# A change to a kernel

A Trainium2 kernel in Tile for eight cores. Each change is traced through the code before it is run; then its result is given, and at the end why.

## The inputs

From the reference program:

~~~python
kernel_name = 'mk_metaformer_d1_conv_nchw512_r4_4e329b'
~~~

The reference program's inputs, by name, type and shape, before any split over the cores:

~~~text
x: bfloat16 [4, 128, 32, 32]
L0_conv_w_scale1: bfloat16 [32, 128, 1, 1]
L0_conv_gn1_g: bfloat16 [32]
L0_conv_gn1_b: bfloat16 [32]
L0_conv_w_cata: bfloat16 [9, 32, 3, 3]
L0_conv_w_catb: bfloat16 [9, 32, 3, 3]
L0_conv_w_catc: bfloat16 [9, 32, 3, 3]
L0_conv_w_catd: bfloat16 [9, 32, 3, 3]
L0_conv_w_scale2: bfloat16 [32, 160, 1, 1]
L0_conv_gn2_g: bfloat16 [32]
L0_conv_gn2_b: bfloat16 [32]
L0_conv_w_scale3: bfloat16 [128, 32, 1, 1]
L0_conv_gn3_g: bfloat16 [128]
L0_conv_gn3_b: bfloat16 [128]
L0_ffn_gate_w: bfloat16 [8, 128]
L0_ffn_w1: bfloat16 [8, 512, 128]
L0_ffn_b1: bfloat16 [8, 512]
L0_ffn_w2: bfloat16 [8, 128, 512]
L0_ffn_b2: bfloat16 [8, 128]
~~~

## The kernel

This version passes the check below.

~~~python
import contextlib
import numpy as np
import ml_dtypes
import concourse.bass as bass
import concourse.tile as tile
from concourse import mybir
from concourse.libnrt import (
    PhysicalAddress,
    get_dma_mask_from_physical,
    logical_to_physical_core_id,
)
BF = mybir.dt.bfloat16
F32 = mybir.dt.float32
AF = mybir.ActivationFunctionType
OP = mybir.AluOpType
AX = mybir.AxisListType
DILS = (1, 4, 8, 12)
GROUPS = [list(range(8))]
def input_shard_spec():
    return {"x": (("core_a", "core_b"), None, None, None)}
def _bf(a):
    return np.ascontiguousarray(a).astype(ml_dtypes.bfloat16)
def _const_a():
    p = np.arange(128)
    g1 = (p[:, None] % 32 == p[None, :] % 32) / 1024.0
    g2 = (p[:, None] // 4 == p[None, :] // 4) / 1024.0
    g3 = (p[:, None] // 4 == p[None, :] // 4) / 8.0
    segm = np.broadcast_to((np.arange(32) % 8 != 0) * 1.0, (128, 32))
    tiles = (p[:, None] // 32 == np.arange(4)[None, :]) * 1.0
    return _bf(np.concatenate([np.eye(128), g1, g2, g3, segm, tiles], axis=1))
def _const_w():
    ewc = np.zeros((36, 4, 4, 4, 9))
    for d in range(4):
        for k in range(9):
            for b in range(4):
                ewc[9 * d + k, b, d, b, k] = 1.0
    ew2 = np.zeros((36, 4, 32, 4))
    for o in range(32):
        for b in range(4):
            ew2[o, b, o, b] = 1.0
    return _bf(np.concatenate([ewc.reshape(36, 576), ew2.reshape(36, 512)], axis=1))
def _const_m():
    q = np.eye(128).reshape(128, 4, 32)
    z = np.zeros((128, 32))
    bm = (np.arange(128)[:, None] % 4 == np.arange(4)[None, :]) * 1.0
    return _bf(
        np.stack(
            [
                np.concatenate([q[:, 0], q[:, 1], z, z, q[:, 2], q[:, 3], bm], axis=1),
                np.concatenate([q[:, 2], q[:, 3], q[:, 0], q[:, 1], z, z, bm[:, ::-1]], axis=1),
            ]
        )
    )
def _win(t, i, j, d):
    slot = 4 + (i - 1) * (4 if d == 1 else d // 4)
    c = 12 + (j - 1) * d
    return t[:, slot, c : c + 32, :].rearrange("p c r -> p (c r)")
def kernel(tc, ins, outs):
    nc = tc.nc
    with (
        tc.sbuf_pool(name="sb", bufs=1) as sb,
        tc.psum_pool(name="ps", bufs=1) as ps,
    ):
        gath = sb.tile([128, 4, 8, 128], BF, name="gath")
        yx = sb.tile([128, 130], F32, name="yx")
        with (
            tc.manual_schedule(
                engines={
                    mybir.EngineType.PE,
                    mybir.EngineType.Activation,
                    mybir.EngineType.DVE,
                    mybir.EngineType.Pool,
                }
            ),
            contextlib.ExitStack() as stack,
        ):
            def collective():
                return stack.enter_context(
                    tc.collective(replica_groups=GROUPS, shared_outs=[gath[:], yx[:]], sems=5)
                )
            _body(tc, nc, ins, outs[0], sb, ps, gath, yx, collective)
def _arms(tc):
    for arm in tc.SwitchCoreId([mybir.EngineType.Pool]):
        rank = arm.logical % 8
        base = arm.logical - rank
        def route(r):
            phys = logical_to_physical_core_id(base + r, arm.node_id_4)
            pa = PhysicalAddress.from_phys(phys)
            return pa.pnc, pa.rid, get_dma_mask_from_physical(arm.pa.phys, phys)
        def mask_between(r, s):
            a = logical_to_physical_core_id(base + r, arm.node_id_4)
            b = logical_to_physical_core_id(base + s, arm.node_id_4)
            return get_dma_mask_from_physical(a, b)
        yield rank, route, mask_between
def _body(tc, nc, ins, out, sb, ps, gath, yx, collective):
    env = {}
    with tc.psum_pool(name="pp", bufs=1) as pp:
        _conv(tc, nc, ins, sb, ps, pp, yx, collective, env)
    with tc.psum_pool(name="p3", bufs=1, reuse_waits="tile") as p3:
        _experts(tc, nc, out, sb, ps, p3, gath, **env)
def _conv(tc, nc, ins, sb, ps, pp, yx, collective, env):
    V, S, G, T = nc.vector, nc.scalar, nc.gpsimd, nc.tensor
    ca_d = nc.inline_tensor(_const_a(), name="kca")
    cw_d = nc.inline_tensor(_const_w(), name="kcw")
    cm_d = nc.inline_tensor(_const_m(), name="kcm")
    x0 = ins["x"][0]
    def bank(shape, name, dt=F32):
        return pp.tile(shape, dt, name=name, tag="b", bufs=7)
    def small(shape, name, dt=F32):
        return ps.tile(shape, dt, name=name, tag="sm", bufs=1)
    def st(shape, name, dt=BF):
        return sb.tile(shape, dt, name=name)
    xw = st([128, 2, 512], "xw")
    xo = st([128, 512], "xo")
    ca = st([128, 548], "ca")
    cw = st([36, 1088], "cw")
    mk = st([128, 196], "mk")
    w1c = st([32, 128], "w1c")
    wc = st([36, 288], "wc")
    w2c = st([32, 160], "w2c")
    w3c = st([128, 32], "w3c")
    prm = [st([128, 1], "prm%d" % q) for q in range(6)]
    w1s = st([128, 8, 4, 128], "w1s")
    w2T = st([128, 4, 8, 128], "w2T")
    gw = st([8, 128], "gw")
    b2c = st([8, 128], "b2c")
    rep8 = st([8, 128], "rep8")
    b2r = st([128, 128], "b2r")
    b2s = st([128, 4, 128], "b2s")
    b1s = st([128, 8, 4], "b1s")
    xdw = st([128, 9, 56, 4], "xdw")
    tb = st([128, 512], "tb")
    combb = st([128, 4, 32], "combb")
    eps2 = st([128, 2], "eps2", F32)
    gm = st([128, 6], "gm", F32)
    zb = st([128, 6], "zb", F32)
    st0 = st([128, 5], "st0", F32)
    rs3 = st([128, 5], "rs3", F32)
    wz = st([128, 1], "wz")
    ones = st([128, 128], "ones")
    center = st([128, 128], "center")
    onef = st([128, 128], "onef", F32)
    V.memset(wz[:], 0.0)
    S.preload_act_table_set("natural_log_exp_and_others")
    nc.sync.dma_start(
        out=xw[:, 0, :].rearrange("p (r c) -> p r c", r=16), in_=x0[:, 0:16, :]
    )
    S.dma_start(out=xw[:, 1, :].rearrange("p (r c) -> p r c", r=16), in_=x0[:, 16:32, :])
    nc.sync.dma_start(out=ca[:], in_=ca_d[:, :])
    S.dma_start(out=w1c[:], in_=ins["L0_conv_w_scale1"][:, :, 0, 0])
    S.dma_start(out=cw[:], in_=cw_d[:, :])
    def load_w1(e0, n):
        nc.sync.dma_start(
            out=w1s[:, e0 : e0 + n],
            in_=ins["L0_ffn_w1"][e0 : e0 + n].rearrange("e (p j) d -> p e j d", j=4),
        )
    load_w1(0, 2)
    for q, n in enumerate("abcd"):
        nc.sync.dma_start(
            out=wc[9 * q : 9 * q + 9, :],
            in_=ins["L0_conv_w_cat" + n][:, :, :, :].rearrange("k c i j -> k (c i j)"),
        )
    nc.sync.dma_start(out=w2c[:], in_=ins["L0_conv_w_scale2"][:, :, 0, 0])
    load_w1(2, 2)
    nc.sync.dma_start(out=w3c[:], in_=ins["L0_conv_w_scale3"][:, :, 0, 0])
    pid = nc.sync.partition_id()
    half = nc.sync.snap(pid % 2)
    nc.sync.dma_start(out=mk[:], in_=cm_d[bass.ds(half, 1), :, :].rearrange("a p i -> (a p) i"))
    G.memset(center[:], -1.0 / 128)
    G.affine_select(
        out=center[:],
        in_=center[:],
        compare_op=OP.not_equal,
        fill=1.0 - 1.0 / 128,
        base=0,
        pattern=[[-1, 128]],
        channel_multiplier=1,
    )
    V.memset(ones[:], 1.0 / 128)
    def param(eng, q, n):
        src = ins["L0_conv_" + n][:]
        if q < 4:
            dims = [[0, 4], [1, 32], [1, 1]] if q < 2 else [[1, 32], [0, 4], [1, 1]]
            src = bass.AP(src.tensor, src.offset, dims)
        else:
            src = src.unsqueeze(1)
        eng.dma_start(out=prm[q][:], in_=src)
    param(G, 0, "gn1_g")
    param(G, 1, "gn1_b")
    G.dma_start(out=b1s[:], in_=ins["L0_ffn_b1"][:, :].rearrange("e (p j) -> p e j", j=4))
    load_w1(4, 4)
    nc.sync.dma_start_transpose(
        out=w2T[:].rearrange("p j e d -> p j (e d)"), in_=ins["L0_ffn_w2"][:, :, :].rearrange("e d h -> (e d) h")
    )
    param(nc.sync, 2, "gn2_g")
    param(nc.sync, 3, "gn2_b")
    param(nc.sync, 4, "gn3_g")
    param(nc.sync, 5, "gn3_b")
    G.dma_start(out=gw[:], in_=ins["L0_ffn_gate_w"][:, :])
    for t in range(4):
        nc.sync.dma_start(
            out=xo[:, 128 * t : 128 * t + 128].rearrange("p (r c) -> p r c", r=4),
            in_=x0[:, bass.ds(half * (28 - 8 * t) + 4 * t, 4), :],
        )
    nc.sync.dma_start(out=b2c[:], in_=ins["L0_ffn_b2"][:, :])
    V.memset(eps2[:, 0:1], 0.0)
    V.memset(eps2[:, 1:2], 1e-5)
    V.memset(zb[:], 0.0)
    V.memset(onef[:], 1.0)
    V.memset(st0[:, 2:3], 2e-5)
    V.memset(rs3[:], 0.0)
    V.memset(xdw[:, :, 0:12, :], 0.0)
    V.memset(xdw[:, :, 44:56, :], 0.0)
    V.memset(tb[96:128, :], 1.0)
    V.memset(combb[:], 0.0)
    ident = ca[:, 0:128]
    segm = ca[:, 512:544]
    ident8 = ca[0:8, 0:8]
    bm = mk[:, 192:196]
    ewc = cw[:, 0:576].rearrange("p (b n) -> p b n", b=4)
    ew2 = cw[:, 576:1088].rearrange("p (b n) -> p b n", b=4)
    gs = st([128, 3, 128], "gs", F32)
    w1m = st([128, 8, 4, 128], "w1m")
    w3r = st([128, 32, 4], "w3r")
    bmf = st([128, 4], "bmf", F32)
    def affine(q):
        V.tensor_copy(gm[:, 2 * q : 2 * q + 1], prm[2 * q][:])
        V.tensor_copy(zb[:, 2 * q + 1 : 2 * q + 2], prm[2 * q + 1][:])
    def sub_w1(*es):
        for e in es:
            G.tensor_sub(
                w1m[:, e, :, 0:127], w1s[:, e, :, 0:127], w1s[:, e, :, 127:128].to_broadcast([128, 4, 127])
            )
    sub_w1(0, 1)
    G.tensor_copy(w1m[:, :, :, 127:128], b1s[:].unsqueeze(3))
    sub_w1(2, 3, 4)
    G.tensor_copy(w3r[:], w3c[:].unsqueeze(2).to_broadcast([128, 32, 4]))
    w1t = st([128, 32], "w1t")
    w1h = st([128, 32], "w1h")
    w1l = st([128, 32], "w1l")
    wcd = st([128, 9, 144], "wcd")
    w2b = st([128, 5, 128], "w2b")
    w3t = st([128, 4, 128], "w3t")
    gwt = st([128, 8], "gwt")
    w1T = st([128, 8, 4, 128], "w1T")
    todo = [0, 1, 2, 3, 4, 5, 7, 6]
    def copy(eng, o, i):
        (V.tensor_copy if eng == "V" else S.copy)(o, i)
    def fill_pe():
        e = todo.pop(0)
        wq = bank([128, 4, 128], "wq", BF)
        for j in range(4):
            T.transpose(wq[:, j, :], w1m[:, e, j, :], ident)
        return lambda eng: copy(eng, w1T[:, e].rearrange("d c (m j) -> d j (c m)", j=4), wq[:])
    def fill(engs):
        for eng in engs:
            fill_pe()(eng)
    def prep_wc(g):
        wq = bank([128, 512], "wq")
        for u in range(3):
            a = wc[:, 3 * g + u : 3 * g + u + 1]
            lt = bass.AP(a.tensor, a.offset, [list(a.ap[0]), [9, 32]])
            for b in range(4):
                T.matmul(
                    wq[32 * b : 32 * b + 32, 144 * u : 144 * u + 144],
                    lhsT=lt,
                    rhs=ewc[:, b, :],
                    start=True,
                    stop=True,
                    tile_position=(0, 32 * b),
                )
        return lambda eng: copy(eng, wcd[:, 3 * g : 3 * g + 3, :].rearrange("p t n -> p (t n)"), wq[:, 0:432])
    def prep_w2(q0, n):
        wq = bank([128, 512], "wq")
        for u in range(n):
            for b in range(4):
                T.matmul(
                    wq[32 * b : 32 * b + 32, 128 * u : 128 * u + 128],
                    lhsT=w2c[:, 32 * (q0 + u) : 32 * (q0 + u) + 32],
                    rhs=ew2[0:32, b, :],
                    start=True,
                    stop=True,
                    tile_position=(0, 32 * b),
                )
        return lambda eng: copy(eng, w2b[:, q0 : q0 + n, :].rearrange("p q n -> p (q n)"), wq[:, 0 : 128 * n])
    def warm(n, cols, name, wp=None):
        wp = bank([128, 512], name) if wp is None else wp
        for _ in range(n):
            T.matmul(
                wp[:, 0:cols],
                lhsT=wz[:].to_broadcast([128, 128]),
                rhs=wz[:].to_broadcast([128, cols]),
                start=True,
                stop=True,
            )
        return wp
    def rms(q, gp, meanwhile=None):
        ab = st([128, 6], "ab%d" % q, F32)
        gv = ab[:, 4:6]
        if q < 2:
            V.tensor_add(gv, gp[:], eps2[:])
            mean = gv[:, 0:1]
        else:
            V.tensor_reduce(gv[:, 1:2], gp[:, 1:5], AX.X, OP.add)
            mean = gp[:, 0:1]
        V.scalar_tensor_tensor(ab[:, 2:3], mean, mean, gv[:, 1:2], OP.mult, OP.subtract, reverse1=True)
        S.activation(ab[:, 2:3], ab[:, 2:3], AF.Ln)
        S.activation(ab[:, 3:4], ab[:, 2:3], AF.Exp, scale=-0.5)
        V.scalar_tensor_tensor(
            gm[:, 2 * q + 1 : 2 * q + 2], mean, -1.0, gm[:, 2 * q : 2 * q + 1], OP.mult, OP.mult
        )
        if meanwhile:
            meanwhile()
        V.scalar_tensor_tensor(
            ab[:, 0:2], gm[:, 2 * q : 2 * q + 2], ab[:, 3:4], zb[:, 2 * q : 2 * q + 2], OP.mult, OP.add
        )
        return ab[:, 0:1], ab[:, 1:2]
    def group_sum(gp, q, parts):
        for i, (l, r) in enumerate(parts):
            T.matmul(gp[:], lhsT=l, rhs=r, start=i == 0, stop=i == len(parts) - 1)
    warm(5, 512, "wp0")
    xc = [bank([128, 256], "xc%d" % q) for q in range(4)]
    for q in range(4):
        T.matmul(
            xc[q][:], lhsT=center[:], rhs=xw[:, q // 2, 256 * (q % 2) : 256 * (q % 2) + 256], start=True, stop=True
        )
    p1 = small([128, 2, 32], "p1")
    T.matmul(p1[:, 0, :], lhsT=w1c[:], rhs=ca[0:32, 0:32], start=True, stop=True)
    V.tensor_copy(w1t[:], p1[:, 0, :])
    warm(2, 256, "wp1")
    T.matmul(p1[:, 1, :], lhsT=center[:], rhs=w1t[:], start=True, stop=True)
    V.tensor_copy(w1h[:], p1[:, 1, :])
    V.tensor_sub(w1l[:], p1[:, 1, :], w1h[:])
    V.tensor_copy(gs[:].rearrange("p a c -> p (a c)"), ca[:, 128:512])
    V.tensor_copy(rep8[:].rearrange("p (i e) -> p i e", i=16), ident8.unsqueeze(1).to_broadcast([8, 16, 8]))
    sq = st([128, 2, 512], "sq")
    zr = bank([128, 256], "zr")[:]
    var = bank([128, 256], "var")[:]
    for q in range(4):
        S.activation(sq[:, q // 2, 256 * (q % 2) : 256 * (q % 2) + 256], xc[q][:], AF.Square)
    for q in range(4):
        T.matmul(
            var[32 * q : 32 * q + 32, :],
            lhsT=ones[:, 0:32],
            rhs=sq[:, q // 2, 256 * (q % 2) : 256 * (q % 2) + 256],
            start=True,
            stop=True,
            tile_position=(0, 32 * q),
        )
    for q in range(4):
        for u, w in enumerate((w1h, w1l)):
            T.matmul(
                zr[32 * q : 32 * q + 32, :],
                lhsT=w[:],
                rhs=xw[:, q // 2, 256 * (q % 2) : 256 * (q % 2) + 256],
                start=u == 0,
                stop=u == 1,
                tile_position=(0, 32 * q),
            )
    rstd = st([128, 256], "rstd", F32)
    S.activation(rstd[:], var, AF.Ln, bias=1e-6)
    S.activation(rstd[:], rstd[:], AF.Exp, scale=-0.5)
    zs = st([128, 256], "zs", F32)
    st1 = st([128, 2], "st1", F32)
    V.tensor_tensor_reduce(zs[:], zr, rstd[:], 1.0, 0.0, OP.mult, OP.add, accum_out=st1[:, 0:1])
    zq = st([128, 256], "zq", F32)
    affine(0)
    gp1 = small([128, 2], "gp1")
    S.activation(zq[:], zs[:], AF.Square, accum_out=st1[:, 1:2])
    ev_wc = [prep_wc(g) for g in range(3)]
    ev_wc[0]("S")
    ev_wc[1]("V")
    group_sum(gp1, 0, [(gs[:, 0, :], st1[:])])
    ev_w2 = prep_w2(0, 3)
    ev_w3 = prep_w2(3, 2)
    ab1 = rms(0, gp1)
    xd = st([128, 256], "xd")
    S.activation(xd[:], zs[:], AF.Relu, bias=ab1[1], scale=ab1[0])
    ev_wc[2]("V")
    ev_w3("V")
    ev_w2("S")
    warm(6, 512, "wp3")
    zw = [bank([128, 512], "zw%d" % s) for s in range(3)]
    edges = (8, 16, 28)
    cuts = []
    for b in range(4):
        i = 0
        while i < 28:
            rho = 4 * b - 12 + i
            if rho < 0:
                q, r, l = 2 + (16 + rho) // 8, (16 + rho) % 8, 64 + 32 * ((16 + rho) // 8)
            elif rho < 16:
                q, r, l = rho // 8, rho % 8, 32 * (rho // 8)
            else:
                q, r, l = 2 + (rho - 16) // 8, (rho - 16) % 8, 128 + 32 * ((rho - 16) // 8)
            n = min(8 - r, 28 - i)
            n = min(n, min(e for e in edges if e > i) - i)
            cuts.append((b, i, n, r, l))
            i += n
    cuts.sort(key=lambda c: ((c[1] - 8) % 28, c[0]))
    for b, i, n, r, l in cuts:
        k = 0 if i < 8 else 1 if i < 16 else 2
        T.matmul(
            zw[k][32 * b : 32 * b + 32, (i - 8 * k) * 32 : (i - 8 * k + n) * 32],
            lhsT=mk[:, l : l + 32],
            rhs=xd[:, 32 * r : 32 * (r + n)],
            start=True,
            stop=True,
            tile_position=(0, 32 * b),
        )
    def put(eng, slot, n, src):
        copy(eng, xdw[:, slot : slot + n, 12:44, :], src.rearrange("p (g r c) -> p g c r", g=n, c=32))
    put("S", 3, 2, zw[1][:, 0:256])
    put("V", 5, 1, zw[2][:, 0:128])
    copy("V", xdw[:, 8, 12:44, 3:4], zw[2][:, 0:32].rearrange("p (r c) -> p c r", c=32))
    put("S", 0, 1, zw[1][:, 96:224])
    copy("S", xdw[:, 8, 12:44, 0:3], zw[1][:, 160:256].rearrange("p (r c) -> p c r", c=32))
    put("V", 6, 2, zw[2][:, 128:384])
    put("S", 1, 2, zw[0][:, 0:256])
    lg = [small([128, 2, 36], "lg0"), bank([128, 2, 36], "lg1")]
    Y = bank([128, 128], "Y")
    lgv = [a[:].rearrange("p d (b k) -> p (d b) k", b=4) for a in lg]
    mx = st([128, 16], "mx", F32)
    ls = st([128, 16, 9], "ls", F32)
    ex = st([128, 16, 9], "ex", F32)
    sm = st([128, 16], "smx", F32)
    rs = st([128, 16], "rs", F32)
    E = st([128, 36, 4], "E")
    Gs = st([128, 36, 128], "Gs")
    P = st([128, 36, 128], "P")
    order = [4, 1, 8, 12]
    widx = [1, 0, 2, 3]
    def logits(u):
        for tap in range(9):
            T.matmul(
                lg[u // 2][:, u % 2, :],
                lhsT=_win(xdw, tap // 3, tap % 3, order[u]),
                rhs=wcd[:, tap, 36 * widx[u] : 36 * widx[u] + 36],
                start=tap == 0,
                stop=tap == 8,
            )
    def proj(j):
        g = bank([128, 4, 128], "g")
        for f in range(4 * j, 4 * j + 4):
            u, tap = divmod(f, 9)
            T.matmul(
                g[:, f % 4, :],
                lhsT=_win(xdw, tap // 3, tap % 3, order[u]),
                rhs=w2b[:, 1 + widx[u], :],
                start=True,
                stop=True,
            )
        return g[:]
    def soft1(u0, n):
        r = slice(4 * u0, 4 * (u0 + n))
        V.tensor_reduce(mx[:, r], lgv[u0 // 2], AX.X, OP.max)
        V.tensor_sub(ls[:, r], lgv[u0 // 2], mx[:, r].unsqueeze(2).to_broadcast([128, 4 * n, 9]))
    def soft2(u0, n):
        r = slice(4 * u0, 4 * (u0 + n))
        S.activation(ex[:, r], ls[:, r], AF.Exp)
    def soft3(u0, n):
        r = slice(4 * u0, 4 * (u0 + n))
        V.tensor_reduce(sm[:, r], ex[:, r], AX.X, OP.add)
        V.reciprocal(rs[:, r], sm[:, r])
        V.tensor_mul(
            E[:, 9 * u0 : 9 * (u0 + n)].rearrange("p (d k) b -> p d b k", k=9),
            ex[:, r].rearrange("p (d b) k -> p d b k", b=4),
            rs[:, r].rearrange("p (d b) -> p d b", b=4).unsqueeze(3).to_broadcast([128, n, 4, 9]),
        )
    def prod(j, src=None, eng=V, a=0, n=4):
        k = slice(4 * j + a, 4 * j + a + n)
        src = Gs[:, k] if src is None else src
        eng.tensor_mul(
            P[:, k].rearrange("p k (o b) -> p k o b", b=4),
            src.rearrange("p k (o b) -> p k o b", b=4),
            E[:, k].unsqueeze(2).to_broadcast([128, n, 32, 4]),
        )
    def accum(*js):
        for j in js:
            for k in range(4 * j, 4 * j + 4):
                T.matmul(Y[:], lhsT=P[:, k, :], rhs=ident, start=False, stop=k == 27)
    def evac(j, g):
        S.copy(Gs[:, 4 * j : 4 * j + 4, :], g)
    def soft1a(u0, n):
        r = slice(4 * u0, 4 * (u0 + n))
        V.tensor_reduce(mx[:, r], lgv[u0 // 2], AX.X, OP.max)
    def soft1b(u0, n):
        r = slice(4 * u0, 4 * (u0 + n))
        V.tensor_sub(ls[:, r], lgv[u0 // 2], mx[:, r].unsqueeze(2).to_broadcast([128, 4 * n, 9]))
    def soft3a(u0, n):
        r = slice(4 * u0, 4 * (u0 + n))
        V.tensor_reduce(sm[:, r], ex[:, r], AX.X, OP.add)
    def soft3b(u0, n):
        r = slice(4 * u0, 4 * (u0 + n))
        V.reciprocal(rs[:, r], sm[:, r])
    def soft3c(u0, n):
        r = slice(4 * u0, 4 * (u0 + n))
        V.tensor_mul(
            E[:, 9 * u0 : 9 * (u0 + n)].rearrange("p (d k) b -> p d b k", k=9),
            ex[:, r].rearrange("p (d b) k -> p d b k", b=4),
            rs[:, r].rearrange("p (d b) -> p d b", b=4).unsqueeze(3).to_broadcast([128, n, 4, 9]),
        )
    logits(0)
    logits(1)
    g0 = proj(0)
    logits(2)
    logits(3)
    S.copy(Gs[:, 0:2, :], g0[:, 0:2, :])
    V.tensor_copy(bmf[:], bm)
    soft1a(0, 2)
    soft1b(0, 2)
    soft2(0, 2)
    S.copy(Gs[:, 2:4, :], g0[:, 2:4, :])
    soft1a(2, 2)
    soft3a(0, 2)
    soft1b(2, 2)
    soft3b(0, 2)
    soft3c(0, 2)
    g1 = proj(1)
    S.copy(Gs[:, 4:6, :], g1[:, 0:2, :])
    soft2(2, 2)
    S.copy(Gs[:, 6:8, :], g1[:, 2:4, :])
    T.matmul(Y[:], lhsT=w2b[:, 0, :], rhs=_win(xdw, 1, 1, 1), start=True, stop=False)
    evac(2, proj(2))
    evac(3, proj(3))
    evac(4, proj(4))
    g8 = proj(8)
    evac(5, proj(5))
    evac(6, proj(6))
    g7 = proj(7)
    prod(0, eng=G)
    soft3a(2, 2)
    soft3b(2, 2)
    prod(1)
    soft3c(2, 2)
    prod(2, eng=G)
    prod(3, eng=G, n=3)
    cc = collective()
    sub_w1(5)
    prod(8, g8)
    prod(4)
    prod(3, a=3, n=1)
    prod(5)
    prod(7, g7)
    prod(6)
    w3g = st([128, 128], "w3g", F32)
    gwh = st([128, 2, 8], "gwh")
    wq3 = small([128, 512], "wq3")
    T.matmul(wq3[:, 0:128], lhsT=w3r[:].rearrange("p o b -> p (o b)"), rhs=ident, start=True, stop=True)
    T.matmul(wq3[:, 128:136], lhsT=gw[:], rhs=ident8, start=True, stop=True)
    T.matmul(wq3[:, 256:384], lhsT=w3r[:].rearrange("p o b -> p (o b)"), rhs=ca[:, 384:512], start=True, stop=True)
    for b in range(4):
        S.mul(w3t[:, b, :], wq3[:, 0:128], bmf[:, b : b + 1])
    S.mul(w3g[:], wq3[:, 256:384], 1.0 / 512)
    S.copy(gwt[:], wq3[:, 128:136])
    accum(1, 0, 8, 4, 2, 5, 7, 3, 6)
    affine(1)
    V.tensor_sub(
        w1m[:, 7, :, 0:127], w1s[:, 7, :, 0:127], w1s[:, 7, :, 127:128].to_broadcast([128, 4, 127])
    )
    ysb = st([128, 130], "ysb", F32)
    ysq = st([128, 128], "ysq")
    S.activation(ysq[:], Y[:], AF.Square, accum_out=ysb[:, 129:130])
    V.tensor_tensor_reduce(ysb[:, 0:128], Y[:], onef[:], 1.0, 0.0, OP.mult, OP.add, accum_out=ysb[:, 128:129])
    for rank, route, _ in _arms(tc):
        pnc, rid, mask = route(rank ^ 1)
        cc.remote_dma(yx[:], ysb[:], remote_sem=cc.sems[0], pid=pnc, routing_id=rid, dma_engine_mask=mask)
        cc.wait_inc(cc.sems[0], bin(mask).count("1"), acquire=[yx[:]])
    fill("VS")
    sub_w1(6)
    fill("V")
    gp2 = small([128, 2], "gp2")
    T.matmul(gp2[:], lhsT=gs[:, 1, :], rhs=ysb[:, 128:130], start=True, stop=False)
    fill("SS")
    T.matmul(gp2[:], lhsT=gs[:, 1, :], rhs=yx[:, 128:130], start=False, stop=True)
    ab2 = rms(1, gp2)
    y2 = st([128, 2, 128], "y2")
    yt = st([128, 128], "yt")
    gq = bank([128, 136], "gq")
    T.matmul(gq[:, 0:8], lhsT=center[:], rhs=gwt[:], start=True, stop=True)
    wp9 = warm(2, 512, "wp9")
    late = [fill_pe() for _ in range(3)]
    warm(2, 512, "", wp9)
    z3o = bank([128, 512], "z3o")
    z3 = [bank([128, 256], "z3%d" % h) for h in range(2)]
    sq3 = st([128, 2, 256], "sq3")
    st3 = st([128, 6], "st3", F32)
    mv3 = st0[:, 0:2]
    S.activation(y2[:, 1, :], yx[:, 0:128], AF.Relu, bias=ab2[1], scale=ab2[0])
    V.tensor_scalar(yt[:], ysb[:, 0:128], ab2[0], ab2[1], OP.mult, OP.add)
    V.tensor_scalar_max(y2[:, 0, :], yt[:], 0.0)
    affine(2)
    V.tensor_reduce(rs3[:, 0:1], y2[:, 0, :], AX.X, OP.add)
    for b in range(4):
        T.matmul(z3o[:, 128 * b : 128 * b + 128], lhsT=w3t[:, b, :], rhs=y2[:, 1, :], start=True, stop=True)
    for b in range(4):
        T.matmul(
            z3[b // 2][:, 128 * (b % 2) : 128 * (b % 2) + 128],
            lhsT=w3t[:, b, :],
            rhs=y2[:, 0, :],
            start=True,
            stop=True,
        )
    T.matmul(gq[:, 8:136], lhsT=rep8[:], rhs=b2c[:], start=True, stop=True)
    V.bn_stats(st3[:], z3o[:])
    V.bn_aggr(mv3, st3[:])
    V.scalar_tensor_tensor(mv3[:, 1:2], mv3[:, 0:1], mv3[:, 0:1], mv3[:, 1:2], OP.mult, OP.add)
    late.pop()("S")
    for h in range(2):
        S.activation(sq3[:, h, :], z3[h][:], AF.Square, scale=2.0**0.5 / 32, accum_out=st0[:, h + 3 : h + 4])
    V.tensor_copy(gwh[:, 0, :], gq[:, 0:8])
    V.tensor_sub(gwh[:, 1, :], gq[:, 0:8], gwh[:, 0, :])
    V.tensor_copy(b2r[:], gq[:, 8:136])
    G.tensor_mul(
        b2s[:], b2r[:].unsqueeze(1).to_broadcast([128, 4, 128]), ca[:, 544:548].unsqueeze(2).to_broadcast([128, 4, 128])
    )
    gp3 = small([128, 8], "gp3")
    T.matmul(gp3[:, 0:5], lhsT=w3g[:], rhs=rs3[:], start=True, stop=False)
    warm(3, 512, "", wp9)
    T.matmul(gp3[:, 0:5], lhsT=gs[:, 2, :], rhs=st0[:], start=False, stop=True)
    warm(2, 512, "wpa")
    for f in late:
        f("S")
    ab3 = rms(2, gp3)
    assert not todo
    x1 = st([128, 512], "x1", F32)
    r3b = st([128, 512], "r3b")
    r3t = st([128, 256], "r3t")
    sq2 = st([128, 512], "sq2")
    xcs = st([128, 512], "xcs", F32)
    ln2 = st([128, 1], "ln2", F32)
    r0 = st([128, 1], "r0")
    e3 = st([128, 3], "e3", F32)
    mh = st([128, 3], "mh", F32)
    r13 = st([128, 3], "r13")
    V.memset(mh[:], -0.5)
    xc2 = [bank([128, 128], "xc20"), bank([128, 384], "xc21")]
    var0 = bank([128, 1], "var0")
    lp = small([128, 4, 8], "lp")
    hv = [slice(256 * h, 256 * h + 256) for h in range(2)]
    f = {n: st([128, 4, 8], "r_" + n, F32) for n in ("m8", "gt", "eq", "cn", "dl", "th")}
    m8, gt, eq, cn, dl, th = (f[n] for n in ("m8", "gt", "eq", "cn", "dl", "th"))
    c0 = st([128, 4], "c0", F32)
    mm = st([128, 4], "mm", F32)
    comb = st([128, 4, 8], "comb", F32)
    tk = [slice(128 * t, 128 * t + 128) for t in range(4)]
    part = (slice(0, 128), slice(128, 512))
    for i in range(2):
        T.matmul(xc2[i][:], lhsT=center[:], rhs=xo[:, part[i]], start=True, stop=False)
    T.matmul(
        lp[:].rearrange("p t e -> p (t e)"),
        lhsT=wz[:].to_broadcast([128, 128]),
        rhs=wz[:].to_broadcast([128, 32]),
        start=True,
        stop=False,
    )
    for t in range(4):
        for u in range(2):
            T.matmul(lp[:, t, :], lhsT=xo[:, tk[t]], rhs=gwh[:, u, :], start=False, stop=False)
    warm(2, 512, "wp4")
    def by_rows(a):
        return a.rearrange("p (b r c) -> p b c r", b=2, r=4)
    def by_rows1(a):
        return a.rearrange("p (r c) -> p c r", r=4)
    def by_cols1(a):
        return a.rearrange("p (c r) -> p c r", r=4)
    def by_cols(a):
        return a.rearrange("p (b c r) -> p b c r", b=2, r=4)
    for t in range(2):
        S.activation(
            by_rows1(r3b[:, tk[t]]), by_cols1(z3[0][:, tk[t]]), AF.Relu, bias=ab3[1], scale=ab3[0]
        )
    V.tensor_scalar(by_rows(r3t[:]), by_cols(z3[1][:]), ab3[0], ab3[1], OP.mult, OP.add)
    V.tensor_scalar_max(r3b[:, hv[1]], r3t[:], 0.0)
    for i in range(2):
        T.matmul(xc2[i][:], lhsT=center[:], rhs=r3b[:, part[i]], start=False, stop=True)
    S.activation(sq2[:, tk[0]], xc2[0][:], AF.Square)
    T.matmul(var0[:], lhsT=sq2[:, tk[0]], rhs=ones[:, 0:1], start=True, stop=True)
    for t in range(4):
        for u in range(2):
            T.matmul(lp[:, t, :], lhsT=r3b[:, tk[t]], rhs=gwh[:, u, :], start=False, stop=t + u == 4)
    V.tensor_copy(xcs[:, tk[0]], xc2[0][:])
    V.tensor_copy(xcs[:, part[1]], xc2[1][:])
    G.tensor_mul(sq2[:, part[1]], xcs[:, part[1]], xcs[:, part[1]])
    S.activation(ln2[:], var0[:], AF.Ln, bias=1e-5)
    S.activation(r0[:], ln2[:], AF.Exp, scale=-0.5)
    S.preload_act_table_set("gelu_and_others")
    warm(1, 512, "wp5")
    rb0 = bank([128, 128], "rb0")
    T.matmul(rb0[:], lhsT=r0[:].to_broadcast([128, 128]), rhs=ident, start=True, stop=True)
    for t in range(4):
        V.max(m8[:, t, :], lp[:, t, :])
    m2 = m8[:, :, 1:2].to_broadcast([128, 4, 8])
    V.tensor_mul(tb[0:127, tk[0]], rb0[0:127, :], xcs[0:127, tk[0]])
    V.tensor_add(mm[:], m8[:, :, 0], m8[:, :, 1])
    V.tensor_tensor(gt[:], lp[:], m2, OP.is_gt)
    V.scalar_tensor_tensor(
        dl[:], lp[:], 2.0, mm[:].unsqueeze(2).to_broadcast([128, 4, 8]), OP.mult, OP.subtract
    )
    V.tensor_tensor(eq[:], lp[:], m2, OP.is_equal)
    V.tensor_mul(dl[:, 0, :], dl[:, 0, :], r0[:].to_broadcast([128, 8]))
    V.tensor_reduce(c0[:], gt[:], AX.X, OP.add)
    V.tensor_tensor_scan(
        cn[:].rearrange("p t e -> p (t e)"), segm, eq[:].rearrange("p t e -> p (t e)"), 0.0, OP.mult, OP.add
    )
    def gate(*ts):
        u = slice(ts[0], ts[-1] + 1)
        S.activation(th[:, u], dl[:, u], AF.Tanh, scale=0.5)
    def gate_sum(*ts):
        u = slice(ts[0], ts[-1] + 1)
        if ts[0] == 0:
            V.tensor_add(cn[:], cn[:], c0[:].unsqueeze(2).to_broadcast([128, 4, 8]))
            V.scalar_tensor_tensor(cn[:], cn[:], 2.0, eq[:], OP.is_le, OP.mult)
            V.tensor_add(gt[:], gt[:], cn[:])
        E = G if ts[0] else V
        E.tensor_scalar(th[:, u], th[:, u], 0.5, 0.5, OP.mult, OP.add)
        E.tensor_mul(comb[:, u], th[:, u], gt[:, u])
        E.tensor_copy(combb[:, u, 0:8], comb[:, u])
    def rest_var():
        var13 = small([128, 3], "var13")
        for t in range(1, 4):
            T.matmul(var13[:, t - 1 : t], lhsT=sq2[:, tk[t]], rhs=ones[:, 0:1], start=True, stop=True)
        V.tensor_scalar_add(e3[:], var13[:], 1e-5)
        G.tensor_tensor(r13[:], e3[:], mh[:], OP.pow)
        G.tensor_add(x1[:], r3b[:], xo[:])
    def rest_scale():
        rb1 = small([128, 384], "rb1")
        for t in range(1, 4):
            T.matmul(
                rb1[:, 128 * t - 128 : 128 * t],
                lhsT=r13[:, t - 1 : t].to_broadcast([128, 128]),
                rhs=ident,
                start=True,
                stop=True,
            )
        V.tensor_mul(tb[0:127, tk[1]], rb1[0:127, 0:128], xcs[0:127, tk[1]])
        V.tensor_mul(dl[:, 1:4], dl[:, 1:4], r13[:].unsqueeze(2).to_broadcast([128, 3, 8]))
        return lambda: V.tensor_mul(tb[0:127, hv[1]], rb1[0:127, 128:384], xcs[0:127, hv[1]])
    env.update(
        cc=cc, pid=pid, tb=tb, w1T=w1T, w2T=w2T, b2s=b2s, x1=x1, gate=gate, gate_sum=gate_sum, rest_var=rest_var, rest_scale=rest_scale, comb=comb, combb=combb, ident=ident
    )
def _experts(tc, nc, out, sb, ps, p3, gath, cc, pid, tb, w1T, w2T, b2s, x1, gate, gate_sum, rest_var, rest_scale, comb, combb, ident):
    V, S, G, T = nc.vector, nc.scalar, nc.gpsimd, nc.tensor
    def st(shape, name, dt=BF):
        return sb.tile(shape, dt, name=name)
    def small(shape, name, dt=F32):
        return ps.tile(shape, dt, name=name, tag="sm", bufs=1)
    cT = st([128, 128], "cT")
    acc = st([128, 4, 128], "acc", F32)
    accb = st([128, 4, 128], "accb")
    osb = st([128, 4, 128], "osb")
    cB = st([128, 128], "cB")
    hgs = st([128, 4, 128], "hgs")
    z5 = st([128, 128], "z5")
    z6 = st([128, 128], "z6")
    def comb_t():
        ct = small([128, 128], "ct", BF)
        T.transpose(ct[:], combb[:].rearrange("p t e -> p (t e)"), ident)
        V.tensor_copy(cT[:], ct[:])
    def spread_last():
        cb = small([128, 128], "cb")
        T.matmul(cb[:], lhsT=combb[:, 3, 7:8].to_broadcast([128, 128]), rhs=ident, start=True, stop=True)
        V.tensor_copy(cB[:], cb[:])
    units = [(t, e) for t in range(4) for e in range(8)]
    last = len(units) - 1
    hs, gss = {}, {}
    def mm1(n):
        t, e = units[n]
        h = p3.tile([128, 4, 128], F32, name="h", tag="h", bufs=5)
        for j in range(4):
            T.matmul(
                h[:, j, :], lhsT=w1T[:, e, j, :], rhs=tb[:, 128 * t : 128 * t + 128], start=True, stop=True
            )
        hs[n] = h
    def act(n):
        hg = sb.tile([128, 4, 128], BF, name="hg", tag="hg", bufs=6)
        h = hs.pop(n)
        if n < last:
            S.activation(hg[:], h[:], AF.Gelu)
        else:
            for a in (0, 2):
                S.activation(hg[:, a : a + 2, :], h[:, a : a + 2, :], AF.Gelu)
        gss[n] = hg
    def scale_last(a):
        V.tensor_mul(
            hgs[:, a : a + 2, :], gss[last][:, a : a + 2, :], cB[:].unsqueeze(1).to_broadcast([128, 2, 128])
        )
    def mm2(n):
        t, e = units[n]
        hg = gss.pop(n)
        if n >= last - 2:
            y = p3.tile([128, 4, 128], F32, name="h", tag="h", bufs=5)[:, 0, :]
        else:
            y = p3.tile([128, 128], F32, name="y", tag="y", bufs=2)[:]
        for j in range(4):
            T.matmul(y, lhsT=hg[:, j, :], rhs=w2T[:, j, e, :], start=j == 0, stop=j == 3)
        c = comb[:, t, e : e + 1]
        if e == 0:
            V.tensor_scalar_mul(acc[:, t, :], y, c)
        elif t == 3 and e > 4:
            S.mul((z5 if e == 5 else z6)[:], y, c)
        else:
            dst = accb if e == (4 if t == 3 else 7) else acc
            V.scalar_tensor_tensor(dst[:, t, :], y, c, acc[:, t, :], OP.mult, OP.add)
    def finish(t):
        o = small([128, 128], "o")
        tok = slice(128 * t, 128 * t + 128)
        T.matmul(o[:], lhsT=b2s[:, t, :], rhs=cT[:], start=True, stop=False)
        if t < 3:
            T.matmul(o[:], lhsT=accb[:, t, :], rhs=ident, start=False, stop=True)
            V.tensor_add(osb[:, t, :], o[:], x1[:, tok])
            G.tensor_copy(gath[:, t, 0, :], osb[:, t, :])
        else:
            for j in range(4):
                if j == 2:
                    T.matmul(o[:], lhsT=accb[:, t, :], rhs=ident, start=False, stop=False)
                    T.matmul(o[:], lhsT=z5[:], rhs=ident, start=False, stop=False)
                T.matmul(o[:], lhsT=w2T[:, j, 7, :], rhs=hgs[:, j, :], start=False, stop=False)
            T.matmul(o[:], lhsT=z6[:], rhs=ident, start=False, stop=True)
            V.tensor_add(osb[:, t, :], o[:], x1[:, tok])
            V.tensor_add(gath[:, t, 0, :], o[:], x1[:, tok])
        for rank, route, mask_between in _arms(tc):
            if rank == 0:
                total = sum(bin(mask_between(r, 0)).count("1") for r in range(1, 8))
                cc.wait_inc(cc.sems[1 + t], total, acquire=[gath[:, t]])
            else:
                pnc, rid, mask = route(0)
                cc.remote_dma(
                    gath[:, t, rank, :],
                    osb[:, t, :],
                    remote_sem=cc.sems[1 + t],
                    pid=pnc,
                    routing_id=rid,
                    dma_engine_mask=mask,
                )
        if t < 3:
            for h in range(2):
                row = 28 - 4 * t if h else 4 * t
                nc.sync.dma_start(
                    out=out[:, :, row : row + 4, :].rearrange("g c r w -> c g (r w)"),
                    in_=gath[:, t].rearrange("c (g h) n -> h c g n", h=2)[h],
                    cond=pid == 0,
                )
        else:
            nc.sync.dma_start(
                out=out[:, :, 12:20, :].rearrange("g c r w -> c g (r w)"),
                in_=gath[:, t].rearrange("c (g h) n -> c g (h n)", h=2),
                cond=pid == 0,
            )
    ahead = 5
    gate(0)
    for n in range(ahead):
        mm1(n)
        if n == 1:
            rest_var()
            gate_sum(0)
        act(n)
    for n in range(last):
        if n == last - 3:
            scale_last(0)
        if n == 2:
            halves = rest_scale()
        mm2(n)
        if n == 3:
            halves()
        if n == last - 3:
            scale_last(2)
        if n + ahead <= last:
            mm1(n + ahead)
            if n == 2:
                gate(1, 2, 3)
            act(n + ahead)
        if n == 4:
            gate_sum(1, 2, 3)
        if n == 7:
            comb_t()
        if n == 10:
            spread_last()
        if n in (9, 17, 25):
            finish(n // 8 - 1)
    finish(3)
~~~

## The check

Each version is built for the chip and then run in the instruction-level simulator with its race detector on. The run must end, and the outputs must be finite and agree with the reference within bounds. A version can fail by a data race, a semaphore race, a deadlock, NaN or inf, wrong values, a read of memory that it has not written, or a refusal by the build. The simulator fills memory that was never written with NaN and refuses most reads of bytes that still belong to an earlier tile. Tile gives a tile its slot at its first write; tiles of one tag take their slots in the order in which the code first writes them, while other ready work may be reordered; a deadlock over slots is found when the kernel is built. The race detector takes semaphore waits and drains, with what follows from them, as order. Queue order serves between TensorE's matmuls and transposes, except in the row-tile case below; on another engine it does not order a compute instruction's write after an earlier compute instruction's read, whatever the distance. It also counts as data races, when nothing orders them, two engines on one PSUM bank and 32-partition quadrant, reads included; two matmuls from different row tiles of one tiling mode into one bank and quadrant; and two Pool instructions in which different Q7 cores both read or both write the same 16 partitions, the cores being counted from each operand's start partition. A wait on an engine's compute instruction covers its earlier compute instructions. Most reads of SBUF or PSUM bytes last written under another tensor's name are refused, padding included.

## Change 1, to the kernel above

~~~diff
--- before.py
+++ after.py
@@ -123,10 +123,8 @@
     w1s = st([128, 8, 4, 128], "w1s")
     w2T = st([128, 4, 8, 128], "w2T")
     gw = st([8, 128], "gw")
-    b2c = st([8, 128], "b2c")
+    b2a = st([128, 8, 128], "b2a")
     rep8 = st([8, 128], "rep8")
-    b2r = st([128, 128], "b2r")
-    b2s = st([128, 4, 128], "b2s")
     b1s = st([128, 8, 4], "b1s")
     xdw = st([128, 9, 56, 4], "xdw")
     tb = st([128, 512], "tb")
@@ -202,7 +200,8 @@
             out=xo[:, 128 * t : 128 * t + 128].rearrange("p (r c) -> p r c", r=4),
             in_=x0[:, bass.ds(half * (28 - 8 * t) + 4 * t, 4), :],
         )
-    nc.sync.dma_start(out=b2c[:], in_=ins["L0_ffn_b2"][:, :])
+    b2d = ins["L0_ffn_b2"][:, :]
+    nc.sync.dma_start(out=b2a[:], in_=bass.AP(b2d.tensor, b2d.offset, [[0, 128], [128, 8], [1, 128]]))
     V.memset(eps2[:, 0:1], 0.0)
     V.memset(eps2[:, 1:2], 1e-5)
     V.memset(zb[:], 0.0)
@@ -601,7 +600,6 @@
             start=True,
             stop=True,
         )
-    T.matmul(gq[:, 8:136], lhsT=rep8[:], rhs=b2c[:], start=True, stop=True)
     V.bn_stats(st3[:], z3o[:])
     V.bn_aggr(mv3, st3[:])
     V.scalar_tensor_tensor(mv3[:, 1:2], mv3[:, 0:1], mv3[:, 0:1], mv3[:, 1:2], OP.mult, OP.add)
@@ -610,10 +608,6 @@
         S.activation(sq3[:, h, :], z3[h][:], AF.Square, scale=2.0**0.5 / 32, accum_out=st0[:, h + 3 : h + 4])
     V.tensor_copy(gwh[:, 0, :], gq[:, 0:8])
     V.tensor_sub(gwh[:, 1, :], gq[:, 0:8], gwh[:, 0, :])
-    V.tensor_copy(b2r[:], gq[:, 8:136])
-    G.tensor_mul(
-        b2s[:], b2r[:].unsqueeze(1).to_broadcast([128, 4, 128]), ca[:, 544:548].unsqueeze(2).to_broadcast([128, 4, 128])
-    )
     gp3 = small([128, 8], "gp3")
     T.matmul(gp3[:, 0:5], lhsT=w3g[:], rhs=rs3[:], start=True, stop=False)
     warm(3, 512, "", wp9)
@@ -737,15 +731,15 @@
         V.tensor_mul(dl[:, 1:4], dl[:, 1:4], r13[:].unsqueeze(2).to_broadcast([128, 3, 8]))
         return lambda: V.tensor_mul(tb[0:127, hv[1]], rb1[0:127, 128:384], xcs[0:127, hv[1]])
     env.update(
-        cc=cc, pid=pid, tb=tb, w1T=w1T, w2T=w2T, b2s=b2s, x1=x1, gate=gate, gate_sum=gate_sum, rest_var=rest_var, rest_scale=rest_scale, comb=comb, combb=combb, ident=ident
+        cc=cc, pid=pid, tb=tb, w1T=w1T, w2T=w2T, b2a=b2a, x1=x1, gate=gate, gate_sum=gate_sum, rest_var=rest_var, rest_scale=rest_scale, comb=comb, combb=combb, ident=ident
     )
-def _experts(tc, nc, out, sb, ps, p3, gath, cc, pid, tb, w1T, w2T, b2s, x1, gate, gate_sum, rest_var, rest_scale, comb, combb, ident):
+def _experts(tc, nc, out, sb, ps, p3, gath, cc, pid, tb, w1T, w2T, b2a, x1, gate, gate_sum, rest_var, rest_scale, comb, combb, ident):
     V, S, G, T = nc.vector, nc.scalar, nc.gpsimd, nc.tensor
     def st(shape, name, dt=BF):
         return sb.tile(shape, dt, name=name)
     def small(shape, name, dt=F32):
         return ps.tile(shape, dt, name=name, tag="sm", bufs=1)
-    cT = st([128, 128], "cT")
+    bt = st([128, 4, 128], "bt", F32)
     acc = st([128, 4, 128], "acc", F32)
     accb = st([128, 4, 128], "accb")
     osb = st([128, 4, 128], "osb")
@@ -753,10 +747,13 @@
     hgs = st([128, 4, 128], "hgs")
     z5 = st([128, 128], "z5")
     z6 = st([128, 128], "z6")
-    def comb_t():
-        ct = small([128, 128], "ct", BF)
-        T.transpose(ct[:], combb[:].rearrange("p t e -> p (t e)"), ident)
-        V.tensor_copy(cT[:], ct[:])
+    def bias(t):
+        for e in range(8):
+            c = comb[:, t, e : e + 1]
+            if e == 0:
+                G.tensor_scalar_mul(bt[:, t, :], b2a[:, e, :], c)
+            else:
+                G.scalar_tensor_tensor(bt[:, t, :], b2a[:, e, :], c, bt[:, t, :], OP.mult, OP.add)
     def spread_last():
         cb = small([128, 128], "cb")
         T.matmul(cb[:], lhsT=combb[:, 3, 7:8].to_broadcast([128, 128]), rhs=ident, start=True, stop=True)
@@ -795,19 +792,20 @@
         for j in range(4):
             T.matmul(y, lhsT=hg[:, j, :], rhs=w2T[:, j, e, :], start=j == 0, stop=j == 3)
         c = comb[:, t, e : e + 1]
-        if e == 0:
+        if e == 0 and t < 3:
             V.tensor_scalar_mul(acc[:, t, :], y, c)
+        elif e == 0:
+            V.scalar_tensor_tensor(acc[:, t, :], y, c, bt[:, t, :], OP.mult, OP.add)
         elif t == 3 and e > 4:
             S.mul((z5 if e == 5 else z6)[:], y, c)
         else:
-            dst = accb if e == (4 if t == 3 else 7) else acc
+            dst = accb if t == 3 and e == 4 else acc
             V.scalar_tensor_tensor(dst[:, t, :], y, c, acc[:, t, :], OP.mult, OP.add)
     def finish(t):
         o = small([128, 128], "o")
         tok = slice(128 * t, 128 * t + 128)
-        T.matmul(o[:], lhsT=b2s[:, t, :], rhs=cT[:], start=True, stop=False)
         if t < 3:
-            T.matmul(o[:], lhsT=accb[:, t, :], rhs=ident, start=False, stop=True)
+            T.matmul(o[:], lhsT=accb[:, t, :], rhs=ident, start=True, stop=True)
             V.tensor_add(osb[:, t, :], o[:], x1[:, tok])
             G.tensor_copy(gath[:, t, 0, :], osb[:, t, :])
         else:
@@ -815,7 +813,7 @@
                 if j == 2:
                     T.matmul(o[:], lhsT=accb[:, t, :], rhs=ident, start=False, stop=False)
                     T.matmul(o[:], lhsT=z5[:], rhs=ident, start=False, stop=False)
-                T.matmul(o[:], lhsT=w2T[:, j, 7, :], rhs=hgs[:, j, :], start=False, stop=False)
+                T.matmul(o[:], lhsT=w2T[:, j, 7, :], rhs=hgs[:, j, :], start=j == 0, stop=False)
             T.matmul(o[:], lhsT=z6[:], rhs=ident, start=False, stop=True)
             V.tensor_add(osb[:, t, :], o[:], x1[:, tok])
             V.tensor_add(gath[:, t, 0, :], o[:], x1[:, tok])
@@ -872,10 +870,14 @@
             act(n + ahead)
         if n == 4:
             gate_sum(1, 2, 3)
-        if n == 7:
-            comb_t()
+            bias(0)
+        if n in (8, 16, 24):
+            t = n // 8 - 1
+            G.tensor_add(accb[:, t, :], acc[:, t, :], bt[:, t, :])
+        if n in (8, 12, 16):
+            bias(n // 4 - 1)
         if n == 10:
             spread_last()
-        if n in (9, 17, 25):
+        if n in (11, 19, 26):
             finish(n // 8 - 1)
     finish(3)
~~~

### Trace

1. The diff in order.
- Tiles: `b2c`, `b2r` and `b2s` go, and `b2a` [128, 8, 128] bf16 arrives.
- Load: the sync DMA now reads `L0_ffn_b2` through `[[0, 128], [128, 8], [1, 128]]`.
- The matmul into `gq[:, 8:136]`, the VectorE copy to `b2r` and the Pool multiply to `b2s` go.
- `env` and the `_experts` signature carry `b2a`.
- `cT` goes and `bt` [128, 4, 128] fp32 arrives.
- `comb_t` (tag `sm`) goes, and `bias(t)` on Pool arrives.
- `mm2`: e=0 of t=3 adds `bt[:, 3, :]`, and e=7 of t<3 writes `acc` instead of `accb`.
- `finish`: the bias matmul goes and the start flags move.
- Main loop: `bias` calls, a Pool add into `accb`, and finishes at 11, 19 and 26.

2. Does the DMA fill `b2a` properly? The source counts are 128, 8 and 128, equal to the destination shape. The largest source index is 7*128+127 = 1023, the last element of an 8 by 128 tensor. The zero step repeats a source only, which the Trainium skill on DMA allows. Each destination element is named once. The old load used the same sync engine without a cast into bf16, and the dtype is the same. The slowest dimension is 128, and the descriptors are far below 65,535 per engine. All of `b2a` is written under its own name before `bias` reads it, with the dependency tracked by the tile.

3. Does removing the `gq` part leave an unwritten read? The remaining readers are `V.tensor_copy(gwh[:, 0, :], gq[:, 0:8])` and the following `tensor_sub`. Columns 0:8 are written by the `center`/`gwt` matmul with start. Columns 8:136 have no reader. `rep8` is still written, with no reader, and `ca[:, 544:548]` likewise merely loses one. The bank's release now depends on fewer accesses, which only makes it earlier. The waits of the removed instructions for `b2c`, `b2r` and `b2s` are gone with those tiles.

4. Is the arithmetic the same? In `mm2`, lhsT is `hg[:, j, :]` (hidden by token), so `y` has tokens on partitions and channels on the free axis. `comb[:, t, e : e + 1]` is one value per token. `bias(t)` computes the sum over e of comb[token, t, e] * b2[e, d] in `bt[token, t, d]`, the same orientation as `acc`. The transposing matmul against `ident` turns it into channels by tokens, matching `x1`. Before, `b2s` held b2 of row e masked to block t, and `cT` the transposed gates: the same sum. Values agree to rounding, with fp32 gates now.

5. Is every token tile given its bias exactly once? For t=0, `bias(0)` is issued at n=4 and the add at n=8: 8//8-1 = 0. For t=1, `bias(1)` is at n=8 (8//4-1 = 1) and the add at n=16. For t=2, `bias(2)` is at n=12 and the add at n=24. For t=3, `bias(3)` is at n=16, and `mm2(24)` is t=3, e=0, reading `bt[:, 3, :]`. No add runs for t=3. Each gets it once.

6. Is `acc` complete when Pool adds it? t=0, e=7 is `mm2(7)`, written on VectorE to `acc[:, 0, :]` one trip before n=8. t=1 ends at `mm2(15)` and t=2 at `mm2(23)`; the adds follow at 16 and 24. Tile tracks the VectorE to Pool dependency and gives a semaphore. Later VectorE writes hit other t slices: `mm2(8)` writes `acc[:, 1, :]`.

7. Who writes `accb` before `finish`? finish(0) at n=11 follows the add at 8, finish(1) at 19 follows 16, and finish(2) at 26 follows 24, since 26//8-1 = 2. For t=3, `mm2(28)` (e=4) writes `accb[:, 3, :]` from `acc`, which has carried the bias since e=0. e=5 and e=6 give `z5` and `z6`, and e=7 comes through `hgs`. All are issued before finish(3).

8. Do the start flags leave PSUM clean? For t<3 one matmul has start and stop true: the `has_written` bits of the zero region are cleared and the output is overwritten. For t=3, j=0 starts, j=1 accumulates, then `accb`, `z5`, j=2, j=3 and `z6`, the last with stop. Every matmul writes 128 by 128, so no stale element is added. A single group is open in the bank, and TensorE completes matmuls in order.

9. Can tag `sm`, one buffer, deadlock? The order in `_experts` is now `var13`, `rb1`, `cb`, then `o` four times. `rb1` is last read by `halves()` at n=3, before `cb` at n=10. `cb` is read by the VectorE copy before `o` at n=11. Each `o` is read by VectorE adds issued before the next. `cB` is needed at n = 31-3 = 28, long after n=10. No first write needs a later-issued reader. Tags `h` and `y` keep their calls.

10. Are the Pool operands legal? `bias` reads `b2a`, `comb` and `bt`, and the add reads `acc` and `bt`: all SBUF, none PSUM, which the Trainium skill on PSUM would forbid. `G.tensor_scalar_mul` with a [128, 1] pointer and `G.scalar_tensor_tensor` are new forms on Pool. The Trainium skill does not say that Pool lacks either; this is the residual doubt. The VectorE form at e=0 of t=3 has one PSUM input, `y`, and `bt` in SBUF, both from partition 0. Accumulation is fp32, so no low-precision complaint arises from `bt`.

11. Do successive Pool instructions race on `bt`? Each `scalar_tensor_tensor` reads what the previous one wrote, and every operand starts at partition 0 with 128 partitions, so each Q7 core keeps its own 16 partitions. Tile also adds the waits for the same-tile dependency. The in-place output coincides exactly with its input. `comb[:, 0]` comes from VectorE in `gate_sum(0)`, and `comb[:, 1:4]` from Pool at n=4 before `bias(0)`; both are tracked.

12. Can longer Pool work block the cores' exchange? Pool also runs `cc.wait_inc` and `remote_dma`. Rank 0 waits at finish(0), with `bias(2)` queued behind it; the other ranks send without waiting for rank 0 at that stage. Counts and semaphores `1 + t` are unchanged. `bias(3)` on rank 0 waits for finish(0) only, and the others' sends never depend on it. There is no cycle.

13. Space: removed per partition are 256+256+1024+256 = 1792 bytes, added 2048+2048 = 4096, growth 2304. That is small.

14. Weighing: sums, indices, slots, flags and cross-core order all close. The riskiest new access is the Pool read of `acc[:, t, :]` at n=8, 16 and 24, closed by `mm2(n-1)` being issued before and tracked by Tile. What remains is whether the builder takes `scalar_tensor_tensor` on Pool, against which nothing printed speaks. The forecast is a pass.

Verdict before the run: it passes the check (chance of passing: 83 in 100).

### Result

The version was refused by the build.

~~~text
ValueError: I-1908: Engine Pool is invalid for TensorScalarPtr instruction. Must be DVE. A scalar_tensor_tensor runs only on the Vector engine (DVE), and the compiler refuses the program. Use nc.vector.scalar_tensor_tensor
~~~

## Trying a fix

The message refuses a Pool `scalar_tensor_tensor`, built as TensorScalarPtr, which must run on DVE. The added lines of `bias(t)` issue that form on `G` for every e from 1 to 7, first through `bias(0)` at n=4. Step 10 left this only as a doubt. A repair can form the gated sum on Pool from forms that the kernel already uses there. `G.tensor_mul` with a broadcast input and `G.tensor_add` supply it, and keep VectorE out of the bias work. `G.tensor_scalar_mul` at e=0 also takes a per-partition scalar tensor, and it is replaced too. Bf16 gates from `combb` match the removed path, and `bp` holds the eight products. The other `scalar_tensor_tensor` calls are on `V`.

~~~diff
--- before.py
+++ after.py
@@ -741,4 +741,5 @@
         return ps.tile(shape, dt, name=name, tag="sm", bufs=1)
     bt = st([128, 4, 128], "bt", F32)
+    bp = st([128, 8, 128], "bp", F32)
     acc = st([128, 4, 128], "acc", F32)
     accb = st([128, 4, 128], "accb")
@@ -749,10 +750,8 @@
     z6 = st([128, 128], "z6")
     def bias(t):
-        for e in range(8):
-            c = comb[:, t, e : e + 1]
-            if e == 0:
-                G.tensor_scalar_mul(bt[:, t, :], b2a[:, e, :], c)
-            else:
-                G.scalar_tensor_tensor(bt[:, t, :], b2a[:, e, :], c, bt[:, t, :], OP.mult, OP.add)
+        G.tensor_mul(bp[:], b2a[:], combb[:, t, 0:8].unsqueeze(2).to_broadcast([128, 8, 128]))
+        G.tensor_add(bp[:, 0:4, :], bp[:, 0:4, :], bp[:, 4:8, :])
+        G.tensor_add(bp[:, 0:2, :], bp[:, 0:2, :], bp[:, 2:4, :])
+        G.tensor_add(bt[:, t, :], bp[:, 0, :], bp[:, 1, :])
     def spread_last():
         cb = small([128, 128], "cb")
~~~

No `scalar_tensor_tensor` or pointer scalar remains on Pool. The product covers all eight experts, and the adds fold eight to four, two and one, so `bt` holds the same sum with bf16 gates as before. `bp` costs 4096 bytes per partition and is reused for each t, with Tile tracking the reuse; all operands start at partition 0. Remaining risks are space and a later fault that the build refusal hid, both judged small. Chance of passing: 86 in 100.

The patched version passed the check.

The run confirms that the check accepts Pool `tensor_mul` and `tensor_add` here, with `bp` fitting; the patched version was not run on a chip. The patch cures the fault. It gives up the fp32 gates and adds 4096 bytes per partition. "keep VectorE out of the bias work" is too wide: at e=0 of t=3 VectorE still adds `bt`. Whether `G.tensor_scalar_mul` would be refused was not tested.

## Why change 1 failed

The deciding rule comes from the builder: an instruction form has to be one that its engine accepts, whatever its operands, and this multiply-add form is accepted on the Vector engine alone. Shapes, memory and ordering play no part. Before the change the bias went through a TensorE matmul and a Pool `tensor_mul`, and the kernel issued its `scalar_tensor_tensor` calls on `V`.

On a chip. The build refuses this version, so no program exists and nothing reaches a chip.

The trace in hindsight. Step 10 went wrong. It settled that all operands lie in SBUF, singled out the new forms on Pool and left them as a residual doubt. Step 14 then turned that doubt into a pass with "nothing printed speaks" against it. A missing rule was taken as permission.

The printed code gave a warning sign, though not the rule: before the change each `scalar_tensor_tensor` is on `V`, while the arithmetic on Pool is `tensor_mul`, `tensor_sub`, `tensor_add`, `tensor_tensor` and a `tensor_scalar` with constant operands. `gate_sum` even puts a `tensor_scalar` on `G` and keeps its `scalar_tensor_tensor` on `V`. The engine rule itself had to be known from the builder.

Step 12 also reasoned falsely, though the refusal does not turn on it. It took `cc.wait_inc` for something that holds Pool on rank 0, with `bias(2)` and `bias(3)` behind it. By default the call only declares that the semaphore will gain a count and executes nothing; rank 0's later reads and writes of `gath[:, t]` wait for that count, and `bias` touches none of it.

Step 5's schedule and step 6's order hold, and the patched version keeps both. Step 13's 2304 bytes of growth recount correctly for the change; the patched version adds `bp` to them.

To carry over. When a change moves work to Pool, check each instruction form against what that engine accepts, apart from its operands: a scalar_tensor_tensor is accepted only on the Vector engine. A form that the passing kernel issues only on `V` is an open question on `G`.
